# A change to a kernel

A Trainium2 kernel in raw Bass. Each change is traced through the code before it is run; then its result is given, and at the end why.

## The inputs

From the reference program:

~~~python
kernel_name = 'mk_decoder_preln_d1_seqx_r4_3f988f'
~~~

The reference program's inputs, by name, type and shape:

~~~text
x: float32 [4, 512, 512]
ctx_1024: float32 [4, 512, 256]
L0_attn_Wq: float32 [512, 512]
L0_attn_Wk: float32 [512, 512]
L0_attn_Wv: float32 [512, 512]
L0_attn_Wo: float32 [512, 512]
L0_xattn_Wq: float32 [128, 256]
L0_xattn_bq: float32 [128]
L0_xattn_Wk: float32 [128, 256]
L0_xattn_bk: float32 [128]
L0_ffn_gate_W_packed: int32 [4096, 256]
L0_ffn_gate_scales: float32 [4096, 16]
L0_ffn_up_W_packed: int32 [4096, 256]
L0_ffn_up_scales: float32 [4096, 16]
L0_ffn_down_W_packed: int32 [512, 2048]
L0_ffn_down_scales: float32 [512, 128]
~~~

## The kernel

This version passes the check below. Parts that the changes do not touch are left out, as marked.

~~~python
from contextlib import ExitStack
import numpy as np
import concourse.bass as bass
from concourse import mybir
F32 = mybir.dt.float32
F16 = mybir.dt.float16
I32 = mybir.dt.int32
U32 = mybir.dt.uint32
I16 = mybir.dt.int16
U8 = mybir.dt.uint8
ALU = mybir.AluOpType
ACT = mybir.ActivationFunctionType
AX = mybir.AxisListType
RMAX = bass.bass_isa.ReduceOp.max
P = 128
B, T, D = 4, 512, 512
HEADS, DH = 16, 32
C, DX = 256, 128
F = 4096
QBLOCK = 32
TT = T // P
KT = D // P
HG = HEADS // 4
UNITS = HG * TT
NB = F // 256
HALF = 768
EPS = 1e-5
XS = 2.0 ** 11
QS = 2.0 ** -18
# ... lines 30 to 36 left out
class Steps:
    def __init__(self, eng, sem, base, per):
        self.eng, self.sem, self.base, self.per, self.k = eng, sem, base, per, 0
    def mark(self, ins):
        ins.then_inc(self.sem, 1)
        self.k += 1
    def settle(self):
        self.eng.wait_ge(self.sem, self.base + self.k)
    def end(self):
        assert self.k == self.per, (self.k, self.per)
def decoder_layer(nc, x, ctx_1024, Wq, Wk, Wv, Wo, xWq, xbq, xWk, xbk, gate_p, gate_s, up_p, up_s, down_p, down_s, out):
    with ExitStack() as ctx:
        def sem(name):
            return ctx.enter_context(nc.semaphore(name))
        def psum(name, shape, dt):
            return ctx.enter_context(nc.psum_tensor(name, shape, dt))
        def keep(name, shape, dt):
# ... lines 54 to 59 stand in the diff
        fac = keep("fac", [P, 7], F32)
        ifac = keep("ifac", [P, 7], F32)
        col = keep("col", [P, 12], F32)
        C_EXP, C_NEXP, C_O, C_G, C_I, C_OUT, C_SG, C_SU, C_SD = (col[:, i:i + 1] for i in range(9))
        tmpc = keep("tmpc", [P, 4], F32)
        first = ExitStack()
        def sb(name, shape, dt):
            return first.enter_context(nc.sbuf_tensor(name, shape, dt))
        stack = sb("stack", [P, 2, HEADS, T], F16)
        w_raw = stack[:].rearrange("p a h t -> p (a h t)").bitcast(F32).rearrange("p (w k n) -> p w k n", w=4, k=KT)
        w_split = sb("w_split", [P, 2, 4, KT, D], F16)
        xn = sb("xn", [P, TT, D], F32)
        xt = sb("xt", [P, 2, KT, T], F16)
        qk = sb("qk", [P, 4, 2, T], F16)
        V = sb("V", [P, TT, D], F32)
        v_tail = sb("v_tail", [P, 2, D], F32)
        prob = sb("prob", [P, 2, 4, T], F32)
        prob_t = sb("prob_t", [P, 2, 4, T], F32)
        o_t = sb("o_t", [P, 2, HG, T], F16)
        att_t = sb("att_t", [P, 2, KT, T], F16)
        c_in = sb("c_in", [P, TT, C], F32)
        c_t = prob_t[:, 0, 0:2, :]
        qk_x = prob_t[:, 1, 0:2, :]
        e_p = prob[:, 0, :, :]
# ... lines 84 to 89 stand in the diff
        ones = V[:].rearrange("p t d -> p (t d)")[:, 0:5 * P]
        o_raw = o_t[:].rearrange("p a h t -> p (a h t)").bitcast(F32)
        gs_in = o_raw[:, 0:1024].rearrange("p (i n k) -> p i n k", i=2, k=D // QBLOCK)
        ds_in = o_raw[:, 1024:1536].rearrange("p (t k) -> p t k", t=KT)
        gu_st = [prob[0:16].rearrange("p a j t -> p (a j t)"), prob_t[0:16].rearrange("p a j t -> p (a j t)")]
        d_st = v_tail[:, 0]
        most = sb("most", [P, 7], F32)
        most_all = sb("most_all", [P, 7], F32)
        expo = sb("expo", [P, 2, 7], I32)
        pk_in = sb("pk_in", [P, 6, C], I32)
        pk_16 = sb("pk_16", [P, 6, C], F16)
        pk_t = sb("pk_t", [P, 2, HALF], I16)
        st6 = sb("st6", [P, TT, 6], F32)
        mv = sb("mv", [P, TT, 2], F32)
        var = sb("var", [P, TT], F32)
        rs = sb("rs", [P, 2, TT], F32)
# ... lines 106 to 113 stand in the diff
        first.close()
        second = ExitStack()
        def sb2(name, shape, dt):
            return second.enter_context(nc.sbuf_tensor(name, shape, dt))
        ring = sb2("ring", [P, 2, 8, 2, HALF], F16)
        xf = sb2("xf", [P, 2, 2, KT, T], F16)
        pk_in2 = sb2("pk_in2", [P, 2, HALF], I16)
        sc_in = sb2("sc_in", [P, 2, HALF], F32)
        bits = sb2("bits", [P, 2, HALF // 2], U32)
        codes = sb2("codes", [P, 2, HALF // 2], U32)
        w_full = sb2("w_full", [P, 2, HALF], F32)
        g_sb = sb2("g_sb", [P, 2, T], F32)
# ... lines 126 to 132 left out
        ld_w, ld_s, ld_x0, ld_x, ld_small = (sem(n) for n in ("ld_w", "ld_s", "ld_x0", "ld_x", "ld_small"))
        ld_ctx, ld_pk = sem("ld_ctx"), sem("ld_pk")
        const_ones, const_done = sem("const_ones"), sem("const_done")
        most_done, all_done, fac_step = sem("most_done"), sem("all_done"), sem("fac_step")
        w_hi, w_lo = sem("w_hi"), sem("w_lo")
        st_full, st_out, st_stored = sem("st_full"), sem("st_out"), sem("st_stored")
        xw_full, xw_done = sem("xw_full"), sem("xw_done")
        ln_step = [sem(f"ln{i}_step") for i in range(3)]
        ln_done = [sem(f"ln{i}_done") for i in range(3)]
        spread_full = [sem(f"spread{i}_full") for i in range(3)]
        spread_hi = [sem(f"spread{i}_hi") for i in range(3)]
        spread_lo = [sem(f"spread{i}_lo") for i in range(3)]
# ... lines 145 to 152 stand in the diff
            sem(n) for n in ("en_full", "en_max", "en_exp", "en_step", "att_full", "att_hi", "att_lo"))
        pk_conv, pk_full, pk_out0, pk_out1, pk_stored = (sem(n) for n in ("pk_conv", "pk_full", "pk_out0", "pk_out1", "pk_stored"))
        xf_stored = sem("xf_stored")
        in_pk, in_xf = [sem("in_pk0"), sem("in_pk1")], [sem("in_xf0"), sem("in_xf1")]
        dq_step, dq_full, dq_hi, dq_lo = (sem(n) for n in ("dq_step", "dq_full", "dq_hi", "dq_lo"))
        g_full, u_full, g_out, sq_out, cube_out, th_out = (sem(n) for n in ("g_full", "u_full", "g_out", "sq_out", "cube_out", "th_out"))
        gel_out, int_out, hid_hi, hid_lo, down_done, acc_full, acc_out = (
# ... lines 160 to 167 stand in the diff
            eng.sem_inc(passed, 1)
        def walk(body):
            def run(eng):
                with eng.Fori(0, B - 1) as n:
                    body(n, False)
                body(B - 1, True)
            return run
# ... lines 175 to 180 stand in the diff
            for i, src in enumerate((gate_s, up_s)):
                sp.dma_start(gs_in[:, i].rearrange("p (n r) k -> p n (r k)", r=2),
                             src.rearrange("(n p r) k -> p n (r k)", p=P, r=2)).then_inc(ld_s, 16)
            sp.dma_start(ds_in[:], down_s.rearrange("(t p) k -> p t k", p=P)).then_inc(ld_s, 16)
            for i, (w, bv) in enumerate(((xWq, xbq), (xWk, xbk))):
                sp.dma_start(xw[:, i], w).then_inc(ld_small, 16)
                sp.dma_start(xb[:, i:i + 1], bv.rearrange("(p a) -> p a", a=1)).then_inc(ld_small, 16)
            for b in range(1, B):
                sp.dma_start(X[:, b * TT:(b + 1) * TT, :], x[b].rearrange("(t p) d -> p t d", p=P)).then_inc(ld_x, 16)
            def load_ctx(n):
                if not isinstance(n, int) or n > 0:
                    sp.wait_ge(ct_full, n * 2)
# ... lines 193 to 206 stand in the diff
                for kk in range(2):
                    hb, piece = (0, kk) if i == 0 else (kk, 2 * (1 - kk))
                    dst = scale_t.rearrange("(n a) k c -> k n a c", a=2)[:, :, hb, 256 * piece:256 * piece + 256]
                    sp.dma_start(dst, gu_st[i][8 * kk:8 * kk + 8, :].rearrange("k (n c) -> k n c", n=NB)).then_inc(st_stored, 16)
            sp.wait_ge(st_out, 17)
# ... lines 212 to 241 stand in the diff
                sp.dma_start(pk_in2[:, slot], packed_t[bass.ds(hb, 1)].rearrange("a p c -> p (a c)")).then_inc(in_pk[ready], 16)
                rows = scale_t[bass.ds(hb, 1)]
                sp.dma_start(sc_in[:, slot], bass.AP(rows.tensor, rows.offset, [[HALF, 8], [0, 16], [1, HALF]])).then_inc(in_pk[ready], 16)
            def load_xf(b, slot, ready):
                sp.dma_start(xf[:, slot].rearrange("p a k t -> p (a k t)"),
                             xf_dram[bass.ds(b, 1)].rearrange("a p c -> p (a c)")).then_inc(in_xf[ready], 16)
            load_xf(0, 0, 0)
            for hb in range(4):
                if hb >= 2:
                    sp.wait_ge(dq_full, hb - 1)
                load_half(hb, hb % 2, hb % 2)
            def mlp_loads(i2, odd, dequant, nxt):
# ... lines 254 to 274 left out
            sp.wait_ge(out_stored, 16 * B)
        @block.gpsimd
        def _(pool):
            nc.gpsimd.memset(ones[:], 1.0).then_inc(const_ones, 1)
            pool.wait_ge(const_ones, 1)
            nc.gpsimd.affine_select(out=mask[:], in_=ones[:], compare_op=ALU.is_ge, fill=0.0, base=3 * P,
                                    pattern=[[-1, 5 * P]], channel_multiplier=1).then_inc(const_done, 1)
            nc.gpsimd.affine_select(out=ident[:], in_=ones[:, 0:P], compare_op=ALU.is_equal, fill=0.0, base=0,
# ... lines 283 to 288 stand in the diff
                pool.wait_ge(v_out, n * TT + TT)
                nc.gpsimd.tensor_tensor(v_tail[:, 1], V[:, 2], V[:, 3], ALU.add).then_inc(vt_step, 1)
                pool.wait_ge(vt_step, n * 2 + 1)
                nc.gpsimd.tensor_tensor(v_tail[:, 0], v_tail[:, 1], V[:, 1], ALU.add).then_inc(vt_step, 1)
# ... lines 293 to 307 stand in the diff
            def three(o, lhs, rhs, first, stop):
                pe.matmul(o, lhs(0), rhs(0), start=first, stop=False)
                pe.matmul(o, lhs(0), rhs(1), start=False, stop=False)
                return pe.matmul(o, lhs(1), rhs(0), start=False, stop=stop)
            def spread(st, n, banks):
                for k in range(KT):
                    for t in range(TT):
                        if st < 2:
                            src = xn[:, t, P * k:P * k + P]
                        else:
                            src = xn[:, t, 256 * (k // 2) + k % 2:256 * (k // 2) + 256:2]
                        mm = pe.transpose(bank[banks + k][:, P * t:P * t + P], src, ident[:])
                    mm.then_inc(spread_full[st], 1)
            def qkv(n):
                pe.wait_ge(spread_lo[0], n * KT + KT)
                for g in range(12):
                    bk = bank[g % 4]
                    if g >= 4:
                        pe.wait_ge(qk_lo, n * 8 + min(g - 3, 8))
                    for k in range(KT):
                        if g < 8:
                            w, c = g % 2, g // 2
                            mm = three(bk[:], lambda a: w_split[:, a, w, k, P * c:P * c + P], lambda a: xt[:, a, k, :], k == 0, k == KT - 1)
                        else:
# ... lines 332 to 381 stand in the diff
                    mm.then_inc(wo_full, 1)
            def mix(n):
                pe.wait_ge(spread_lo[1], n * KT + KT)
                pe.wait_ge(att_lo, n * KT + KT)
                for t in range(TT):
                    for k in range(KT):
                        mm = three(bank[t][:], lambda a: xt[:, a, k, P * t:P * t + P], lambda a: att_t[:, a, k, :], k == 0, k == KT - 1)
                    mm.then_inc(mix_full, 1)
            def context(n):
                pe.wait_ge(ld_ctx, n * 16 + 16)
                for cc in range(2):
                    for t in range(TT):
                        mm = pe.transpose(bank[4 + cc][:, P * t:P * t + P], c_in[:, t, P * cc:P * cc + P], ident[:])
                    mm.then_inc(ct_full, 1)
                pe.wait_ge(ct_done, n * 2 + 2)
                for i in range(2):
                    for cc in range(2):
                        mm = pe.matmul(bank[6 + i][:], xw_t[:, cc, i, :], c_t[:, cc, :], start=(cc == 0), stop=(cc == 1))
                    mm.then_inc(qkx_full, 1)
# ... lines 401 to 403 left out
                pe.wait_ge(en_step, n * 5 + 5)
                for k in range(KT):
# ... lines 406 to 427 stand in the diff
                    if i > 0:
                        pe.wait_ge(st_out, q + 1)
                    for e in range(4):
                        mm = pe.transpose(bank[q][0:16, P * e:P * e + P], gs_in[:, i, 4 * q + e, :], ident[:])
                    mm.then_inc(st_full, 1)
            pe.wait_ge(st_out, 9)
            for t in range(KT):
                mm = pe.transpose(bank[0][:, P * t:P * t + P], ds_in[:, t, :], ident[:])
            mm.then_inc(st_full, 1)
            pe.wait_ge(ld_small, 64)
            pe.wait_ge(st_out, 10)
            for cc in range(2):
                for i in range(2):
                    mm = pe.transpose(bank[1][:, 256 * cc + P * i:256 * cc + P * i + P], xw[:, i, P * cc:P * cc + P], ident[:])
            mm.then_inc(xw_full, 1)
# ... lines 443 to 447 left out
            qkv(0)
            pe.wait_ge(v_out, TT)
# ... lines 450 to 466 stand in the diff
                    qkv(n + 1)
                    pe.wait_ge(v_out, (n + 2) * TT)
# ... lines 469 to 471 left out
                if not last:
                    pe.wait_ge(x2_done, n * TT + TT)
                    context(n + 1)
                    pe.wait_ge(en_exp, (n + 2) * TT)
# ... lines 476 to 486 stand in the diff
                g4 = 4 * ((it // 4) % 2)
                nbl, r = s // 2, s % 2
# ... lines 489 to 492 left out
                for which in range(2):
                    done = (g_full, u_full)[which]
                    bk = bank[2 * (s % 2) + which]
                    if not (isinstance(it, int) and it == 0 and s < 2):
                        pe.wait_ge((sq_out, int_out)[which], 4 * it + s - 1)
                    for k in range(KT):
# ... lines 499 to 508 left out
                        mm = three(bk[:], w, lambda a: xf[:, par, a, k, :], k == 0, k == KT - 1)
                    mm.then_inc(done, 1)
            def down(it, par, s):
# ... lines 512 to 521 left out
                for t in range(TT):
                    mm = three(bank[4 + t][:], lambda a: hid[:, s % 2, a, P * t:P * t + P], w, s == 0, s == 3)
# ... lines 524 to 540 left out
        def _(act):
            def spread_heads(st, n, banks):
                for k in range(KT):
                    act.wait_ge(spread_full[st], n * KT + k + 1)
                    nc.scalar.activation(xt[:, 0, k, :], bank[banks + k][:], ACT.Copy, scale=XS).then_inc(spread_hi[st], 1)
            def qkv_heads(n):
                for g in range(12):
# ... lines 548 to 575 stand in the diff
                    nc.scalar.copy(c_t[:, cc, :], bank[4 + cc][:]).then_inc(ct_done, 1)
                for i in range(2):
                    act.wait_ge(qkx_full, n * 2 + i + 1)
                    nc.scalar.activation(qk_x[:, i, :], bank[6 + i][:], ACT.Identity, bias=xb[:, i:i + 1]).then_inc(qkx_done, 1)
                for m in range(TT):
                    act.wait_ge(en_max, n * TT + m + 1)
                    nc.scalar.activation(e_p[:, m, :], bank[m][:], ACT.Exp, bias=x_nm[:, m:m + 1],
                                         accum_out=x_den[:, m:m + 1]).then_inc(en_exp, 1)
                for k in range(KT):
                    act.wait_ge(att_full, n * KT + k + 1)
                    nc.scalar.copy(att_t[:, 0, k, :], bank[4 + k][:]).then_inc(att_hi, 1)
# ... lines 587 to 590 left out
            for i in range(2):
                for q in range(8):
                    act.wait_ge(st_full, 8 * i + q + 1)
                    nc.scalar.activation(gu_st[i][:, 512 * q:512 * q + 512], bank[q][0:16, :], ACT.Copy,
                                         scale=(C_SG, C_SU)[i][0:16]).then_inc(st_out, 1)
# ... lines 596 to 598 left out
            nc.scalar.copy(xw_t[:].rearrange("p a b c -> p (a b c)"), bank[1][:]).then_inc(xw_done, 1)
# ... lines 600 to 602 left out
            act.wait_ge(st_stored, 16 * (4 + NB))
            context(0)
            def body(n, last):
# ... lines 606 to 608 left out
                    exp(n, 0, j)
                for u in range(UNITS):
# ... lines 611 to 639 stand in the diff
                nc.scalar.copy(ring[:, 0, slot] if isinstance(slot, int) else ring[:, 0, bass.ds(slot, 1)].rearrange("p a b c -> p (a b) c"),
                               w_full[:]).then_inc(dq_hi, 1)
            def gate(it, s):
                q = s % 2
                step = 4 * it + s
                early = isinstance(it, int) and it == 0 and s < 2
# ... lines 646 to 648 left out
                nc.scalar.activation(g_sb[:, q], bank[2 * q][:], ACT.Copy, scale=C_G).then_inc(g_out, 1)
                if not early:
                    act.wait_ge(cube_out, step - 1)
                nc.scalar.activation(sq[:, q], bank[2 * q][:], ACT.Square, scale=C_G).then_inc(sq_out, 1)
                act.wait_ge(cube_out, step + 1)
                nc.scalar.activation(th[:, q], cube[:, q], ACT.Tanh, scale=GELU_A * GELU_B).then_inc(th_out, 1)
                act.wait_ge(int_out, step + 1)
                if not early:
                    act.wait_ge(down_done, step - 1)
                nc.scalar.copy(hid[:, q, 0], inter[:, q]).then_inc(hid_hi, 1)
            def iteration(it, deq, nxt):
                for s in range(4):
                    if s < 3:
                        gate(it, s + 1)
# ... lines 663 to 670 stand in the diff
            gate(0, 0)
            iteration(0, True, True)
# ... lines 673 to 678 left out
        def _(dve):
            def norm(st, n):
                steps = Steps(dve, ln_step[st], n * LN_STEPS, LN_STEPS)
                tile = lambda t: X[:, t, :] if isinstance(t, int) else X[:, bass.ds(t, 1), :].rearrange("p a d -> p (a d)")
# ... lines 683 to 705 left out
            def spread_tails(st, n, banks):
                for k in range(KT):
                    dve.wait_ge(spread_hi[st], n * KT + k + 1)
                    nc.vector.scalar_tensor_tensor(xt[:, 1, k, :], bank[banks + k][:], XS, xt[:, 0, k, :],
                                                   ALU.mult, ALU.subtract).then_inc(spread_lo[st], 1)
            def qkv_tails(n):
                for g in range(8):
                    dve.wait_ge(qk_hi, n * 8 + g + 1)
                    nc.vector.scalar_tensor_tensor(qk[:, g % 4, 1, :], bank[g % 4][:], QS, qk[:, g % 4, 0, :],
# ... lines 715 to 753 stand in the diff
                    at = n * TT + t
                    xv = X[:, at, :] if isinstance(at, int) else X[:, bass.ds(at, 1), :].rearrange("p a d -> p (a d)")
                    nc.vector.scalar_tensor_tensor(xv, bank[banks + t][:], factor, xv, ALU.mult, ALU.add).then_inc(done, 1)
                alone(dve, done, n * TT + TT)
            def context(n):
# ... lines 759 to 762 left out
                nc.vector.reciprocal(x_rden[:], x_den[:]).then_inc(en_step, 1)
                dve.wait_ge(en_step, n * 5 + 1)
                for m in range(TT):
                    nc.vector.tensor_scalar(e_p[:, m, :], e_p[:, m, :], x_rden[:, m:m + 1], AS, ALU.mult, ALU.mult).then_inc(en_step, 1)
# ... lines 767 to 812 left out
            steps.mark(nc.vector.tensor_tensor(C_OUT, tmpc[:, 0:1], r(SD), ALU.mult))
            steps.settle()
            steps.end()
            for w in range(4):
                dve.wait_ge(w_hi, w + 1)
                nc.vector.scalar_tensor_tensor(w_split[:, 1, w], w_raw[:, w], fac[:, w:w + 1], w_split[:, 0, w],
                                               ALU.mult, ALU.subtract).then_inc(w_lo, 1)
            spread_tails(0, 0, 0)
            dve.wait_ge(w_lo, 4)
# ... lines 822 to 828 stand in the diff
                    norm(0, n + 1)
                for j in range(4):
                    row_max(n, 0, j)
                    if j > 0:
                        shift(n, 0, j - 1)
# ... lines 834 to 861 stand in the diff
                residual(n, wo_full, 4, C_O, x1_done)
                norm(1, n)
                if not last:
                    qkv_tails(n + 1)
                spread_tails(1, n, 4)
                residual(n, mix_full, 0, 1.0 / (XS * AS), x2_done)
                norm(2, n)
# ... lines 869 to 882 stand in the diff
                dve.wait_ge(in_pk[par], 32 * (hb // 2) + 32)
                words = pk_in2[:, par].bitcast(U32)
# ... lines 885 to 969 left out
~~~

## The check

Each version is built for the chip and then run in the instruction-level simulator with its race detector on. The run must end, and the outputs must be finite and agree with the reference within bounds. A version can fail by a data race, a semaphore race, a deadlock, NaN or inf, wrong values, a read of memory that it has not written, or a refusal by the build. The simulator fills memory that was never written with NaN and refuses most reads of bytes that still belong to an earlier tile.

## Change 1, to the kernel above

~~~diff
--- before.py
+++ after.py
@@ -54,6 +54,7 @@
             return ctx.enter_context(nc.sbuf_tensor(name, shape, dt))
         packed_t = nc.dram_tensor("packed_t", (2 * NB, P, HALF), I16, kind="Internal").ap()
         scale_t = nc.dram_tensor("scale_t", (2 * NB, 8, HALF), F32, kind="Internal").ap()
+        qk_dram = nc.dram_tensor("qk_dram", (2, 2, D, T), F16, kind="Internal").ap()
         xf_dram = nc.dram_tensor("xf_dram", (B, P, 2 * KT * T), F16, kind="Internal").ap()
         bank = [psum(f"bank{i}", [P, 512], F32) for i in range(8)]
         X = keep("X", [P, B * TT, D], F32)
@@ -84,6 +85,9 @@
         xw = sb("xw", [P, 2, C], F32)
         xw_t = sb("xw_t", [P, 2, 2, DX], F32)
         xb = sb("xb", [P, 2], F32)
+        o_sum = sb("o_sum", [P, T], F32)
+        r_den = sb("r_den", [P, 2, P], F32)
+        counts = sb("counts", [P, 3, 32], F32)
         mask = sb("mask", [P, 5 * P], F32)
         ident = sb("ident", [P, P], F32)
         ident16 = sb("ident16", [P, P], F16)
@@ -106,8 +110,6 @@
         rsi = sb("rsi", [P, TT], I32)
         mx = sb("mx", [P, 2, 4], F32)
         nmx = sb("nmx", [P, 2, 4], F32)
-        den = sb("den", [P, 2, 4], F32)
-        rden = sb("rden", [P, 2, 4], F32)
         x_nm = sb("x_nm", [P, 4], F32)
         x_den = sb("x_den", [P, 4], F32)
         x_rden = sb("x_rden", [P, 4], F32)
@@ -145,8 +147,8 @@
         qkv_full, qk_hi, qk_lo, v_out, vt_step = (sem(n) for n in ("qkv_full", "qk_hi", "qk_lo", "v_out", "vt_step"))
         stacked = [sem(f"stacked{i}") for i in range(4)]
         s_full, max_done, shift_done, exp_done = (sem(n) for n in ("s_full", "max_done", "shift_done", "exp_done"))
-        den_step, norm_done, t_full = sem("den_step"), sem("norm_done"), sem("t_full")
-        pt_act, pt_dve, av_done, o_hi, o_lo = (sem(n) for n in ("pt_act", "pt_dve", "av_done", "o_hi", "o_lo"))
+        qk_in, t_full = [sem(f"qk_in{i}") for i in range(4)], sem("t_full")
+        pt_act, pt_dve, av_done, o_step, o_hi, o_lo = (sem(n) for n in ("pt_act", "pt_dve", "av_done", "o_step", "o_hi", "o_lo"))
         wo_full, x1_done, mix_full, x2_done = (sem(n) for n in ("wo_full", "x1_done", "mix_full", "x2_done"))
         ct_full, ct_done, qkx_full, qkx_done = (sem(n) for n in ("ct_full", "ct_done", "qkx_full", "qkx_done"))
         en_full, en_max, en_exp, en_step, att_full, att_hi, att_lo = (
@@ -160,8 +162,7 @@
             sem(n) for n in ("gel_out", "int_out", "hid_hi", "hid_lo", "down_done", "acc_full", "acc_out"))
         out_stored, passed = sem("out_stored"), sem("passed")
         LN_STEPS = 4 + 4 + 3 + 9
-        DEN_STEPS = {0: 2, 1: 2, 2: 1, 3: 1}
-        UNIT_DEN = [sum(DEN_STEPS[v % TT] for v in range(u)) for u in range(UNITS + 1)]
+        ROWS = 4 * UNITS
         wide = [min(T, (i + 2) * P) for i in range(TT)]
         def alone(eng, sem, value):
             eng.wait_ge(sem, value)
@@ -175,6 +176,7 @@
         block = ctx.enter_context(nc.Block())
         @block.sync
         def _(sp):
+            sp.sem_inc(xf_stored, 16)
             sp.dma_start(X[:, 0:TT, :], x[0].rearrange("(t p) d -> p t d", p=P)).then_inc(ld_x0, 16)
             for w, src in enumerate((Wq, Wk, Wv, Wo)):
                 sp.dma_start(w_raw[:, w], src.rearrange("(k p) n -> p k n", p=P)).then_inc(ld_w, 16)
@@ -193,14 +195,20 @@
                 sp.dma_start(c_in[:], ctx_1024[n].rearrange("(t p) c -> p t c", p=P) if isinstance(n, int)
                              else ctx_1024[bass.ds(n, 1)].rearrange("a (t p) c -> p (a t) c", p=P)).then_inc(ld_ctx, 16)
             def stack_heads(n):
+                def fetch(g):
+                    c, which = g // 2, g % 2
+                    sp.wait_ge(qk_in[g % 4], n * 32 + 16 * (g // 4) + 16)
+                    for part in range(4):
+                        hl = part % 2 if which == 0 else part // 2
+                        sp.dma_start(stack[32 * part:32 * part + 32, which, 4 * c:4 * c + 4, :],
+                                     qk_dram[which, hl, P * c:P * c + P, :].rearrange("(j d) t -> d j t", d=DH)).then_inc(stacked[g % 4], 16)
                 for g in range(2 * HG):
                     c, which = g // 2, g % 2
                     sp.wait_ge(qk_lo, n * 2 * HG + g + 1)
-                    for j in range(4):
-                        for part in range(4):
-                            hl = part % 2 if which == 0 else part // 2
-                            sp.dma_start(stack[32 * part:32 * part + 32, which, 4 * c + j, :],
-                                         qk[32 * j:32 * j + 32, g % 4, hl, :]).then_inc(stacked[g % 4], 16)
+                    sp.dma_start(qk_dram[which, :, P * c:P * c + P, :].rearrange("a p t -> p a t"), qk[:, g % 4]).then_inc(qk_in[g % 4], 16)
+                    if g > 0:
+                        fetch(g - 1)
+                fetch(2 * HG - 1)
             load_ctx(0)
             for i in range(2):
                 sp.wait_ge(st_out, 8 * (i + 1))
@@ -212,30 +220,34 @@
             for nb in range(NB):
                 sp.dma_start(scale_t[2 * nb + 1, :, 256:768], d_st[8 * nb:8 * nb + 8, :]).then_inc(st_stored, 16)
             stack_heads(0)
+            def load_packed(nb):
+                for i, src in enumerate((gate_p, up_p)):
+                    rows = src.rearrange("(n p r) w -> n p r w", p=P, r=2)
+                    sp.dma_start(pk_in[:, 2 * i:2 * i + 2, :], rows[bass.ds(nb, 1)].rearrange("a p r w -> p (a r) w")).then_inc(ld_pk, 16)
+                cols = down_p.rearrange("(t p) (n w) -> n p t w", p=P, w=P)
+                sp.dma_start(pk_in[:, 4:6, :].rearrange("p a (b w) -> p (a b) w", w=P),
+                             cols[bass.ds(nb, 1)].rearrange("a p t w -> p (a t) w")).then_inc(ld_pk, 16)
             def body(n, last):
-                if not last:
-                    load_ctx(n + 1)
-                    stack_heads(n + 1)
+                first_nb = n * (NB // B)
+                load_packed(first_nb)
                 for r in range(NB // B):
-                    nb = n * (NB // B) + r
-                    if r > 0 or not isinstance(n, int) or n > 0:
-                        pass
-                    sp.wait_ge(pk_conv, nb)
-                    for i, src in enumerate((gate_p, up_p)):
-                        rows = src.rearrange("(n p r) w -> n p r w", p=P, r=2)
-                        sp.dma_start(pk_in[:, 2 * i:2 * i + 2, :], rows[bass.ds(nb, 1)].rearrange("a p r w -> p (a r) w")).then_inc(ld_pk, 16)
-                    cols = down_p.rearrange("(t p) (n w) -> n p t w", p=P, w=P)
-                    sp.dma_start(pk_in[:, 4:6, :].rearrange("p a (b w) -> p (a b) w", w=P),
-                                 cols[bass.ds(nb, 1)].rearrange("a p t w -> p (a t) w")).then_inc(ld_pk, 16)
+                    nb = first_nb + r
+                    if r + 1 < NB // B:
+                        sp.wait_ge(pk_conv, nb + 1)
+                        load_packed(nb + 1)
                     sp.wait_ge(pk_out0, nb + 1)
                     sp.dma_start(packed_t[bass.ds(2 * nb, 1)].rearrange("a p c -> p (a c)"), pk_t[:, 0]).then_inc(pk_stored, 16)
                     sp.wait_ge(pk_out1, nb + 1)
                     sp.dma_start(packed_t[bass.ds(2 * nb + 1, 1)].rearrange("a p c -> p (a c)"), pk_t[:, 1]).then_inc(pk_stored, 16)
+                sp.wait_ge(pk_stored, 32 * (first_nb + NB // B))
+                if not last:
+                    load_ctx(n + 1)
+                    stack_heads(n + 1)
                 sp.wait_ge(spread_lo[2], (n + 1) * KT)
                 sp.dma_start(xf_dram[bass.ds(n, 1)].rearrange("a p c -> p (a c)"),
                              xt[:].rearrange("p a k t -> p (a k t)")).then_inc(xf_stored, 16)
             walk(body)(sp)
-            sp.wait_ge(xf_stored, 16 * B)
+            sp.wait_ge(xf_stored, 16 * B + 16)
             sp.wait_ge(pk_stored, 16 * 2 * NB)
             sp.wait_ge(st_stored, 16 * (4 + NB))
             def load_half(hb, slot, ready):
@@ -283,6 +295,8 @@
                                     pattern=[[-1, P]], channel_multiplier=1).then_inc(const_done, 1)
             nc.gpsimd.affine_select(out=ident16[:], in_=ones[:, 0:P], compare_op=ALU.is_equal, fill=0.0, base=0,
                                     pattern=[[-1, P]], channel_multiplier=1).then_inc(const_done, 1)
+            for i in range(3):
+                nc.gpsimd.memset(counts[:, i, :], 1.0 + i).then_inc(const_done, 1)
             pool.wait_ge(most_done, 7)
             nc.gpsimd.partition_all_reduce(most_all[:], most[:], P, RMAX).then_inc(all_done, 1)
             def value_sums(n):
@@ -293,15 +307,16 @@
             pool.wait_ge(st_stored, 16 * (4 + NB))
             value_sums(0)
             def body(n, last):
-                if not last:
-                    value_sums(n + 1)
                 for r in range(NB // B):
                     nb = n * (NB // B) + r
-                    pool.wait_ge(ld_pk, (nb + 1) * 48)
-                    alone(pool, pk_full, 2 * nb)
+                    if r > 0:
+                        pool.wait_ge(pk_full, 2 * nb)
+                    alone(pool, ld_pk, (nb + 1) * 48)
                     nc.gpsimd.tensor_copy(pk_16[:].rearrange("p a w -> p (a w)"),
                                           pk_in[:].rearrange("p a w -> p (a w)").bitcast(U8)
                                           .rearrange("p (c four) -> p c four", four=4)[:, :, 0]).then_inc(pk_conv, 1)
+                if not last:
+                    value_sums(n + 1)
             walk(body)(pool)
         @block.tensor
         def _(pe):
@@ -332,50 +347,55 @@
                             s = g - 8
                             mm = three(bk[:], lambda a: xt[:, a, k, P * s:P * s + P], lambda a: w_split[:, a, 2, k, :], k == 0, k == KT - 1)
                     mm.then_inc(qkv_full, 1)
-            def scores(n, u):
+            def scores(n, u, j):
                 hg, i = u // TT, u % TT
-                if i == 0:
+                if i == 0 and j == 0:
                     for g in (2 * hg, 2 * hg + 1):
-                        pe.wait_ge(stacked[g % 4], n * 512 + 256 * (g // 4) + 256)
-                for j in range(4):
-                    if u > 0:
-                        pe.wait_ge(exp_done, n * 4 * UNITS + 4 * (u - 1) + j + 1)
-                    h = 4 * hg + j
-                    pe.matmul(bank[j][:, 0:wide[i]], stack[:, 0, h, P * i:P * i + P], stack[:, 1, h, 0:wide[i]],
-                              start=True, stop=True).then_inc(s_full, 1)
-            def turn(n, u):
+                        pe.wait_ge(stacked[g % 4], n * 128 + 64 * (g // 4) + 64)
+                if u > 0:
+                    pe.wait_ge(exp_done, n * ROWS + 4 * (u - 1) + j + 1)
+                h = 4 * hg + j
+                pe.matmul(bank[j][:, 0:wide[i]], stack[:, 0, h, P * i:P * i + P], stack[:, 1, h, 0:wide[i]],
+                          start=True, stop=True).then_inc(s_full, 1)
+            def turn(n, u, j):
                 i = u % TT
-                for j in range(4):
-                    pe.wait_ge(norm_done, n * 4 * UNITS + 4 * u + j + 1)
-                    if j < 2 and u == 0:
-                        pass
-                    elif j == 1:
-                        pe.wait_ge(pt_dve, n * UNITS + u)
-                    elif j == 0:
+                pe.wait_ge(exp_done, n * ROWS + 4 * u + j + 1)
+                if j >= 2:
+                    pe.wait_ge(pt_act, n * 3 * UNITS + 3 * u + j - 1)
+                elif u > 0:
+                    if j == 0:
                         pe.wait_ge(pt_act, n * 3 * UNITS + 3 * u)
                     else:
-                        pe.wait_ge(pt_act, n * 3 * UNITS + 3 * u + j - 1)
-                    for k in range(wide[i] // P):
-                        mm = pe.transpose(bank[4 + j % 2][:, P * k:P * k + P], prob[:, u % 2, j, P * k:P * k + P], ident[:])
-                    mm.then_inc(t_full, 1)
+                        pe.wait_ge(pt_dve, n * UNITS + u)
+                    if i == 0:
+                        pe.wait_ge((pk_out0, pk_out1)[j], n * (NB // B) + u // TT)
+                for k in range(wide[i] // P):
+                    mm = pe.transpose(bank[4 + j % 2][:, P * k:P * k + P], prob[:, u % 2, j, P * k:P * k + P], ident[:])
+                mm.then_inc(t_full, 1)
             def values(n, u):
                 hg, i = u // TT, u % TT
                 pe.wait_ge(pt_act, n * 3 * UNITS + 3 * u + 3)
                 pe.wait_ge(pt_dve, n * UNITS + u + 1)
                 if u == 0:
                     pe.wait_ge(vt_step, n * 2 + 2)
-                if i == 0 and hg >= 2:
-                    pe.wait_ge(o_lo, n * HG + hg - 1)
+                if u >= 2:
+                    pe.wait_ge(o_step, n * 2 * UNITS + 2 * u - 2)
                 blocks = wide[i] // P
-                for k in range(blocks):
-                    v = v_tail[:, i, :] if i < 2 and k == blocks - 1 else V[:, k, :]
-                    for j in range(4):
-                        h = 4 * hg + j
-                        mm = pe.matmul(bank[6 + hg % 2][32 * j:32 * j + 32, P * i:P * i + P], v[:, DH * h:DH * h + DH],
-                                       prob_t[:, u % 2, j, P * k:P * k + P], start=(k == 0), stop=(k == blocks - 1))
+                out_bank = bank[6 + u % 2]
+                for what in range(2):
+                    for k in range(blocks):
+                        beyond = k == blocks - 1 and i < TT - 1
+                        v = v_tail[:, i, :] if beyond and i < 2 else V[:, k, :]
+                        for j in range(4):
+                            h = 4 * hg + j
+                            lhs = v[:, DH * h:DH * h + DH] if what == 0 else counts[:, TT - 2 - i if beyond else 0, :]
+                            mm = pe.matmul(out_bank[32 * j:32 * j + 32, P * what:P * what + P], lhs,
+                                           prob_t[:, u % 2, j, P * k:P * k + P], start=(k == 0), stop=(k == blocks - 1))
                 mm.then_inc(av_done, 1)
             def out_proj(n):
                 pe.wait_ge(o_lo, n * HG + HG)
+                pe.wait_ge(pk_out0, (n + 1) * (NB // B))
+                pe.wait_ge(pk_out1, (n + 1) * (NB // B))
                 for t in range(TT):
                     for k in range(KT):
                         mm = three(bank[4 + t][:], lambda a: o_t[:, a, k, P * t:P * t + P], lambda a: w_split[:, a, 3, k, :], k == 0, k == KT - 1)
@@ -406,22 +426,22 @@
                     for m in range(TT):
                         mm = pe.transpose(bank[4 + k][:, P * m:P * m + P], e_p[:, m, P * k:P * k + P], ident[:])
                     mm.then_inc(att_full, 1)
-            def repack(n):
-                for r in range(NB // B):
-                    nb = n * (NB // B) + r
-                    pe.wait_ge(pk_conv, nb + 1)
-                    for half in range(2):
-                        use = 2 * r + half
-                        if use >= 4:
-                            pe.wait_ge((pk_out0, pk_out1)[half], nb - 1)
-                        bk = bank[use % 4][:].bitcast(F16)
-                        tiles = [[(0, 0), (1, 0)], [(0, 1), (1, 1)], [(2, 0), (3, 0)]] if half == 0 else \
-                                [[(2, 1), (3, 1)], [(4, 0), (4, 1)], [(5, 0), (5, 1)]]
-                        for q in range(3):
-                            for e, (a, w) in enumerate(tiles[q]):
-                                mm = pe.transpose(bk[:, 256 * q + P * e:256 * q + P * e + P], pk_16[:, a, P * w:P * w + P], ident16[:])
-                        mm.then_inc(pk_full, 1)
-            pe.wait_ge(const_done, 3)
+            def repack(n, r):
+                nb = n * (NB // B) + r
+                pe.wait_ge(pk_conv, nb + 1)
+                for half in range(2):
+                    if half == 0:
+                        pe.wait_ge(pt_act, n * 3 * UNITS + 3 * (TT * r + 3) + 3)
+                    else:
+                        pe.wait_ge(pt_dve, n * UNITS + TT * r + 4)
+                    bk = bank[4 + half][:].bitcast(F16)
+                    tiles = [[(0, 0), (1, 0)], [(0, 1), (1, 1)], [(2, 0), (3, 0)]] if half == 0 else \
+                            [[(2, 1), (3, 1)], [(4, 0), (4, 1)], [(5, 0), (5, 1)]]
+                    for q in range(3):
+                        for e, (a, w) in enumerate(tiles[q]):
+                            mm = pe.transpose(bk[:, 256 * q + P * e:256 * q + P * e + P], pk_16[:, a, P * w:P * w + P], ident16[:])
+                    mm.then_inc(pk_full, 1)
+            pe.wait_ge(const_done, 6)
             pe.wait_ge(ld_s, 48)
             for i in range(2):
                 for q in range(8):
@@ -450,17 +470,21 @@
             context(0)
             def body(n, last):
                 pe.wait_ge(att_lo, n * KT + KT)
-                scores(n, 0)
+                for j in range(4):
+                    scores(n, 0, j)
                 for u in range(UNITS):
-                    if u + 1 < UNITS:
-                        scores(n, u + 1)
-                    if u > 0:
-                        values(n, u - 1)
-                    turn(n, u)
+                    for j in range(4):
+                        if u + 1 < UNITS:
+                            scores(n, u + 1, j)
+                        if j == 2 and u > 0:
+                            values(n, u - 1)
+                        turn(n, u, j)
+                    if u % TT == TT - 1:
+                        repack(n, u // TT)
                 values(n, UNITS - 1)
                 if not last:
                     pe.wait_ge(ln_done[0], n + 2)
-                    pe.wait_ge(exp_done, (n + 1) * 4 * UNITS)
+                    pe.wait_ge(exp_done, (n + 1) * ROWS)
                     spread(0, n + 1, 0)
                 out_proj(n)
                 if not last:
@@ -476,11 +500,8 @@
                     pe.wait_ge(att_lo, (n + 2) * KT)
                 else:
                     pe.wait_ge(x2_done, n * TT + TT)
-                repack(n)
                 pe.wait_ge(ln_done[2], n + 1)
                 spread(2, n, 4)
-                pe.wait_ge(pk_out0, (n + 1) * (NB // B))
-                pe.wait_ge(pk_out1, (n + 1) * (NB // B))
                 pe.wait_ge(spread_lo[2], (n + 1) * KT)
             walk(body)(pe)
             def gate_up(it, par, s):
@@ -548,28 +569,34 @@
                     act.wait_ge(qkv_full, n * 12 + g + 1)
                     if g < 8:
                         if g >= 4:
-                            act.wait_ge(stacked[g % 4], n * 512 + 256)
+                            act.wait_ge(qk_in[g % 4], n * 32 + 16)
                         elif not isinstance(n, int) or n > 0:
-                            act.wait_ge(stacked[g % 4], n * 512)
+                            act.wait_ge(qk_in[g % 4], n * 32)
                         nc.scalar.activation(qk[:, g % 4, 0, :], bank[g % 4][:], ACT.Copy, scale=QS).then_inc(qk_hi, 1)
                     else:
                         nc.scalar.copy(V[:, g - 8, :], bank[g % 4][:]).then_inc(v_out, 1)
             def exp(n, u, j):
                 i = u % TT
-                act.wait_ge(shift_done, n * 4 * UNITS + 4 * u + j + 1)
+                act.wait_ge(shift_done, n * ROWS + 4 * u + j + 1)
                 if u >= 2:
-                    act.wait_ge(t_full, n * 4 * UNITS + 4 * (u - 2) + j + 1)
-                nc.scalar.activation(prob[:, u % 2, j, 0:wide[i]], bank[j][:, 0:wide[i]], ACT.Exp, bias=nmx[:, u % 2, j:j + 1],
-                                     scale=C_EXP, accum_out=den[:, u % 2, j:j + 1]).then_inc(exp_done, 1)
+                    act.wait_ge(t_full, n * ROWS + 4 * (u - 2) + j + 1)
+                nc.scalar.activation(prob[:, u % 2, j, 0:wide[i]], bank[j][:, 0:wide[i]], ACT.Exp,
+                                     bias=nmx[:, u % 2, j:j + 1]).then_inc(exp_done, 1)
             def turned(n, u, j):
                 i = u % TT
-                act.wait_ge(t_full, n * 4 * UNITS + 4 * u + j + 1)
+                act.wait_ge(t_full, n * ROWS + 4 * u + j + 1)
                 if u >= 2:
                     act.wait_ge(av_done, n * UNITS + u - 1)
                 nc.scalar.copy(prob_t[:, u % 2, j, 0:wide[i]], bank[4 + j % 2][:, 0:wide[i]]).then_inc(pt_act, 1)
             def out_head(n, hg):
-                act.wait_ge(av_done, n * UNITS + 4 * hg + 4)
-                nc.scalar.activation(o_t[:, 0, hg, :], bank[6 + hg % 2][:], ACT.Copy, scale=QS).then_inc(o_hi, 1)
+                act.wait_ge(o_step, n * 2 * UNITS + 8 * hg + 8)
+                nc.scalar.copy(o_t[:, 0, hg, :], o_sum[:]).then_inc(o_hi, 1)
+            def repacked(n, r):
+                nb = n * (NB // B) + r
+                act.wait_ge(pk_full, 2 * nb + 1)
+                if r > 0:
+                    act.wait_ge(pk_stored, 32 * nb)
+                nc.scalar.copy(pk_t[:, 0], bank[4][:].bitcast(F16)[:, 0:HALF]).then_inc(pk_out0, 1)
             def context(n):
                 for cc in range(2):
                     act.wait_ge(ct_full, n * 2 + cc + 1)
@@ -611,29 +638,25 @@
                     for j in range(4):
                         if u + 1 < UNITS:
                             exp(n, u + 1, j)
-                        if j > 0:
-                            turned(n, u, j - 1)
-                    if u > 0 and u % 4 == 0:
-                        out_head(n, u // 4 - 1)
+                        if j < 3:
+                            turned(n, u, j)
+                    if u % TT == TT - 1:
+                        repacked(n, u // TT)
+                    if u % TT == 1 and u > TT:
+                        out_head(n, u // TT - 1)
                 out_head(n, HG - 1)
                 if not last:
-                    if not isinstance(n, int) or n > 0:
-                        act.wait_ge(xf_stored, n * 16)
+                    act.wait_ge(xf_stored, n * 16 + 16)
                     spread_heads(0, n + 1, 0)
                     qkv_heads(n + 1)
-                elif B > 1:
-                    act.wait_ge(xf_stored, n * 16)
+                else:
+                    act.wait_ge(xf_stored, n * 16 + 16)
                 spread_heads(1, n, 4)
                 if not last:
                     context(n + 1)
-                for r in range(NB // B):
-                    nb = n * (NB // B) + r
-                    act.wait_ge(pk_full, 2 * nb + 1)
-                    act.wait_ge(pk_stored, 32 * nb)
-                    nc.scalar.copy(pk_t[:, 0], bank[2 * r % 4][:].bitcast(F16)[:, 0:HALF]).then_inc(pk_out0, 1)
                 spread_heads(2, n, 4)
             walk(body)(act)
-            act.wait_ge(xf_stored, 16 * B)
+            act.wait_ge(xf_stored, 16 * B + 16)
             act.wait_ge(pk_stored, 16 * 2 * NB)
             def dequant(hb, slot):
                 act.wait_ge(dq_full, hb + 1)
@@ -663,8 +686,8 @@
                     elif nxt:
                         gate(it + 1, 0)
                     if s == 0 and deq:
-                        if not isinstance(it, int) or it >= 4:
-                            act.wait_ge(down_done, 4 * (it // 4) * 4)
+                        if not isinstance(it, int) or it > 0:
+                            act.wait_ge(down_done, 4 * it)
                         dequant(it + 4, (it + 4) % 8)
             for hb in range(4):
                 dequant(hb, hb)
@@ -715,39 +738,39 @@
                                                    ALU.mult, ALU.subtract).then_inc(qk_lo, 1)
             def row_max(n, u, j):
                 i = u % TT
-                alone(dve, s_full, n * 4 * UNITS + 4 * u + j + 1)
+                alone(dve, s_full, n * ROWS + 4 * u + j + 1)
                 nc.vector.tensor_tensor_reduce(out=bank[j][:, 0:wide[i]], in0=bank[j][:, 0:wide[i]],
-                                               in1=mask[:, P * (3 - i):P * (3 - i) + wide[i]], scale=1.0,
+                                               in1=mask[:, P * (3 - i):P * (3 - i) + wide[i]], scale=C_EXP,
                                                scalar=0.0 if i < TT - 1 else NEG, op0=ALU.mult, op1=ALU.max,
                                                accum_out=mx[:, u % 2, j:j + 1]).then_inc(max_done, 1)
             def shift(n, u, j):
-                dve.wait_ge(max_done, n * 4 * UNITS + 4 * u + j + 1)
-                nc.vector.tensor_scalar(nmx[:, u % 2, j:j + 1], mx[:, u % 2, j:j + 1], C_NEXP, None, ALU.mult).then_inc(shift_done, 1)
-            def recip(n, u):
-                i = u % TT
-                base = n * UNIT_DEN[UNITS] + UNIT_DEN[u]
-                dve.wait_ge(exp_done, n * 4 * UNITS + 4 * u + 4)
-                beyond = T - wide[i]
-                if DEN_STEPS[i] == 2:
-                    nc.vector.scalar_tensor_tensor(den[:, u % 2, :], prob[:, u % 2, :, wide[i] - 1], float(beyond), den[:, u % 2, :],
-                                                   ALU.mult, ALU.add).then_inc(den_step, 1)
-                    dve.wait_ge(den_step, base + 1)
-                nc.vector.reciprocal(rden[:, u % 2, :], den[:, u % 2, :]).then_inc(den_step, 1)
-                dve.wait_ge(den_step, base + DEN_STEPS[i])
-            def normalise(n, u, j):
-                w = wide[u % TT]
-                nc.vector.tensor_scalar(prob[:, u % 2, j, 0:w], prob[:, u % 2, j, 0:w], rden[:, u % 2, j:j + 1], None,
-                                        ALU.mult).then_inc(norm_done, 1)
+                dve.wait_ge(max_done, n * ROWS + 4 * u + j + 1)
+                nc.vector.tensor_scalar(nmx[:, u % 2, j:j + 1], mx[:, u % 2, j:j + 1], -1.0, None, ALU.mult).then_inc(shift_done, 1)
             def turned(n, u):
                 i = u % TT
-                dve.wait_ge(t_full, n * 4 * UNITS + 4 * u + 4)
+                dve.wait_ge(t_full, n * ROWS + 4 * u + 4)
                 if u >= 2:
                     dve.wait_ge(av_done, n * UNITS + u - 1)
                 nc.vector.tensor_copy(prob_t[:, u % 2, 3, 0:wide[i]], bank[5][:, 0:wide[i]]).then_inc(pt_dve, 1)
+            def divide(n, u):
+                hg, i = u // TT, u % TT
+                dve.wait_ge(av_done, n * UNITS + u + 1)
+                nc.vector.reciprocal(r_den[:, u % 2, :], bank[6 + u % 2][:, P:2 * P]).then_inc(o_step, 1)
+                if i == 0 and hg > 0:
+                    dve.wait_ge(o_hi, n * HG + hg)
+                    dve.wait_ge(o_lo, n * HG + hg)
+                dve.wait_ge(o_step, n * 2 * UNITS + 2 * u + 1)
+                nc.vector.scalar_tensor_tensor(o_sum[:, P * i:P * i + P], bank[6 + u % 2][:, 0:P], QS, r_den[:, u % 2, :],
+                                               ALU.mult, ALU.mult).then_inc(o_step, 1)
             def out_tail(n, hg):
                 dve.wait_ge(o_hi, n * HG + hg + 1)
-                nc.vector.scalar_tensor_tensor(o_t[:, 1, hg, :], bank[6 + hg % 2][:], QS, o_t[:, 0, hg, :],
-                                               ALU.mult, ALU.subtract).then_inc(o_lo, 1)
+                nc.vector.tensor_tensor(o_t[:, 1, hg, :], o_sum[:], o_t[:, 0, hg, :], ALU.subtract).then_inc(o_lo, 1)
+            def repacked(n, r):
+                nb = n * (NB // B) + r
+                dve.wait_ge(pk_full, 2 * nb + 2)
+                if r > 0:
+                    dve.wait_ge(pk_stored, 32 * nb)
+                nc.vector.tensor_copy(pk_t[:, 1], bank[5][:].bitcast(F16)[:, 0:HALF]).then_inc(pk_out1, 1)
             def residual(n, full, banks, factor, done):
                 for t in range(TT):
                     dve.wait_ge(full, n * TT + t + 1)
@@ -822,7 +845,7 @@
             qkv_tails(0)
             context(0)
             context_tails(0)
-            dve.wait_ge(const_done, 3)
+            dve.wait_ge(const_done, 6)
             dve.wait_ge(ld_x, 16 * (B - 1))
             def body(n, last):
                 if not last:
@@ -834,28 +857,25 @@
                 shift(n, 0, 3)
                 for u in range(UNITS):
                     nxt = u + 1 < UNITS
-                    if u > 0:
-                        turned(n, u - 1)
-                    if nxt:
-                        row_max(n, u + 1, 0)
-                        row_max(n, u + 1, 1)
-                        shift(n, u + 1, 0)
-                    recip(n, u)
-                    normalise(n, u, 0)
-                    normalise(n, u, 1)
-                    if nxt:
-                        row_max(n, u + 1, 2)
-                        shift(n, u + 1, 1)
-                    normalise(n, u, 2)
-                    if nxt:
-                        row_max(n, u + 1, 3)
-                        shift(n, u + 1, 2)
-                    normalise(n, u, 3)
+                    for j in range(4):
+                        if nxt:
+                            row_max(n, u + 1, j)
+                            if j > 0:
+                                shift(n, u + 1, j - 1)
+                        if u > 0 and j == 0:
+                            turned(n, u - 1)
+                            if u % TT == 0:
+                                repacked(n, u // TT - 1)
+                        if u > 1 and j == 2:
+                            divide(n, u - 2)
+                            if u % TT == 1 and u > TT:
+                                out_tail(n, u // TT - 1)
                     if nxt:
                         shift(n, u + 1, 3)
-                    if u > 0 and u % 4 == 0:
-                        out_tail(n, u // 4 - 1)
                 turned(n, UNITS - 1)
+                repacked(n, HG - 1)
+                divide(n, UNITS - 2)
+                divide(n, UNITS - 1)
                 out_tail(n, HG - 1)
                 if not last:
                     spread_tails(0, n + 1, 0)
@@ -869,14 +889,9 @@
                 if not last:
                     context(n + 1)
                     context_tails(n + 1)
-                for r in range(NB // B):
-                    nb = n * (NB // B) + r
-                    dve.wait_ge(pk_full, 2 * nb + 2)
-                    dve.wait_ge(pk_stored, 32 * nb)
-                    nc.vector.tensor_copy(pk_t[:, 1], bank[(2 * r + 1) % 4][:].bitcast(F16)[:, 0:HALF]).then_inc(pk_out1, 1)
                 spread_tails(2, n, 4)
             walk(body)(dve)
-            dve.wait_ge(xf_stored, 16 * B)
+            dve.wait_ge(xf_stored, 16 * B + 16)
             dve.wait_ge(pk_stored, 16 * 2 * NB)
             def dequant(hb, slot, par):
                 steps = Steps(dve, dq_step, hb * 6, 6)
~~~

### Trace

1. The hunks in order:
 - `qk_dram` is added in DRAM. `o_sum`, `r_den` and `counts` are added in SBUF; `den` and `rden` are removed.
 - Semaphores `qk_in[4]` and `o_step` are added; `den_step` and `norm_done` go. `ROWS = 32*2 = 64`.
 - sync: `sem_inc(xf_stored, 16)` comes first; `stack_heads` goes through DRAM; `load_packed` runs before stacking; the xf wait is 16*B+16.
 - pool: `counts` memsets are added; `alone` moves from `pk_full` to `ld_pk`; `value_sums` comes last.
 - PE: `scores` and `turn` work per row, `values` adds a counts product, `repack(n, r)` uses banks 4 and 5, and `const_done` is waited to 6.
 - ACT: the `qk_in` waits, `exp` without scale, `out_head`, `repacked`, and the dequant wait `down_done >= 4*it`.
 - DVE: `row_max` scaled by `C_EXP`, `shift` by -1, `divide`, `out_tail`, `repacked`.

2. Units: `HG = 4`, `TT = 4`, `UNITS = 16`, so `ROWS = 64`. Each unit makes four `s_full`, `exp_done` and `t_full`. `NB//B = 4` repacks per batch match `u//TT` in 0..3. No count mismatch.

3. Row max: `out=bank[j]`, `scale=C_EXP`, op0 mult. The result is bank*mask*C_EXP, written back to the bank, and exp then applies only the bias `-mx`. Previously the scale was applied in exp, so the values agree. Are masked scores 0? The mask is 0 or 1, so they stay 0, as before. `C_EXP` as scale is a `[P,1]` pointer, while `scalar=0.0` is an immediate. `ifac` fills `C_EXP` before body (the Steps end). Is the max accumulation applied after scale? The old form multiplied in0*in1*scale and then reduced by op1. With a positive factor both orders match. Whether the instruction accepts a pointer scale rests on its builder; the Trainium skill says a scalar operand may be an immediate or `[P,1]`.

4. Tail columns: for i<3 the width is (i+2)*128, and its last block is fully masked, so each row there holds exp(-mx). The total denominator is the sum over real columns plus count*exp(-mx). For i=0 the blocks are 0 and 1; block 1 stands for blocks 1, 2 and 3, so weight 3. `counts[:, TT-2-i]` for i=0 is index 2, value 3.0. For i=1 it is index 1, value 2, for blocks 2 and 3. For i=2, index 0, value 1, for block 3. For i=3 `beyond` is false, index 0. The values use `v_tail[:,0]` for i=0 (V1+V2+V3), `v_tail[:,1]` for i=1, and V[3] for i=2. Correct.

5. The counts product: out partitions 32j, columns P..2P, lhs `[128,32]` of ones. It puts the denominator for each query column on 32 partitions. `r_den[:, u%2]` has shape `[P,P]`. Then `bank[...][:,0:P]*QS*r_den` is right. It reads one PSUM input and one SBUF input.

6. PSUM flags in `values`: for what=0, groups j write different quadrants with start at k=0, so only one group is open per quadrant. For what=1 the start clears the bits of the whole bank there, but the what=0 group is finished and data stays. Closed.

7. Bank 6+u%2 reuse: `values(n,u)` waits `o_step >= 32n+2u-2`, which is `divide(u-2)` complete (2(u-1)). For u=0 and 1 at n>0, banks 6 and 7 were used by `out_proj` (4..7), then mix and context. PE waited before `att_lo`, `en_exp` and x-tail work. Between batches, `spread(2, n, 4)` uses 4..7 and PE waits `spread_lo[2]` in the body. Closed.

8. Does DVE deadlock? In DVE order at u, j=0: `row_max(u+1,0)`, `turned(u-1)` needing `t_full 4(u-1)+4`, then `repacked(u//4-1)` when u%4==0, needing `pk_full`. PE at u-1=3: scores(4,j), turn(3,j), then `repack(0)`. Repack waits `pt_act 3*3+3=12` and `pt_dve 4`. DVE `turned(3)` comes at u=4, j=0, after `row_max(4,*)` (done in u=3) and `row_max(5,0)`, which needs `s_full` of scores(5,0). PE issues scores(5,0) only in its u=4 loop, after `repack(n,0)`. Repack half 1 waits `pt_dve >= 4`, which is `turned(3)`.

9. The suspicion from step 8 is whether DVE's `row_max(n, u+1, j)` at u=4, j=0 really precedes `turned(3)`. The printed body is `for j: if nxt: row_max(n,u+1,j) ...; if u > 0 and j == 0: turned(n,u-1)`. At u=4, `row_max(5,0)` executes `alone(dve, s_full, 64n+4*5+0+1 = 21)`. PE's scores: the four initial ones give 4, and u=0..3 add 16 more, making 20. The 21st is in PE u=4, j=0, after `if u % TT == TT-1: repack(n, 0)` at u=3. So DVE waits for `s_full` 21, PE waits in repack for `pt_dve` 4, and `pt_dve` 4 comes only from DVE's `turned(3)`, queued behind that row_max.10. Could another path release it? PE is in order: `repack` half 0 passes on `pt_act 12`, then half 1 blocks on `pt_dve >= 4`. `turn(3,3)` was issued, so `t_full` 16 arrives, but DVE is not there yet: `turned(0)`, `(1)` and `(2)` ran at u=1, 2 and 3, giving `pt_dve = 3`. Nothing else printed increments `pt_dve`, and nothing but `scores` increments `s_full`. The last trip differs: at u=15 `nxt` is false and `turned(15)` comes right after the loop, so r=3 would be free, but r=0 stops first. The cycle closes in the first batch.

11. Other places, briefly.
 - `qk_dram` reuse: `fetch(g)` waits `qk_in` 32n+16*(g//4)+16, and each g adds 16, so its bytes have landed. Slot reuse of `qk` waits the same `qk_in`. Rewriting `qk_dram` for n+1 comes after PE consumption through the `qk_lo` chain and earlier `stacked` waits.
 - `counts` reaches `const_done` 6, waited by PE and DVE.
 - ACT at u=3: `turned(3,0..2)`, then `repacked(0)` on `pk_full` 1, which half 0 gives. `out_head` is not reached before the stall.
 - Space grows by about 3.4 KiB of SBUF and is not decisive. The Trainium skill (SBUF page) gives about 208 KiB usable, and the total cannot be formed.
 - `down_done >= 4*it` is stricter than before and late; for it≥1 it follows the earlier downs, whose order is in unprinted lines.

12. Weighing: the wait cycle is certain on every schedule and comes before any output. PE in `repack(0,0)` needs `turned(0,3)`, and DVE holds that behind `row_max(0,5,0)`, which needs `scores(0,5,0)` from PE after the repack. Other engines cannot break it. A build refusal over the pointer scale would come earlier but is only possible. The forecast is a hang.

Verdict before the run: it deadlocks (chance of passing: 4 in 100).

### Result

The version deadlocked.

~~~text
DeadlockException: Deadlock detected!
simulate(): machine quiescent with 17 timeline(s) still parked — deadlock:
  Core 0: DVE waits for PE, PE waits for DVE.
  The program has branches, so an instruction said to be still to come may never run.
  Core 0: DVE is stuck at I-7453 (EventSemaphore, just before kernel.py:742): s_full (Sem143) is 20 and must be >= 21. PE I-915 (Matmult, kernel.py:358) adds 1 on each pass of its loop, and PE is stuck in that loop at I-1206; 127 more instructions would add to it.
  Core 0: PE is stuck at I-1206 (Matmult, kernel.py:442): pt_dve (Sem153) is 3 and must be >= 4. DVE I-7343 (TensorCopy, kernel.py:754) adds 1 on each pass of its loop, and DVE is stuck in that loop at I-7453; 31 more instructions would add to it.
  Core 0: ACT is stuck at I-5913 (EventSemaphore, just before kernel.py:583): shift
~~~

## Trying a fix

Steps 8 to 10 found it: `s_full` 20 of 21 is DVE in `row_max(0, 5, 0)`, `pt_dve` 3 of 4 is PE in `repack(0, 0)`. The ACT line is cut. The same slip awaits at u=5: `out_tail` waits for `out_head`, queued behind `exp(6, 2)`, which needs a later `shift`.

~~~diff
--- before.py
+++ after.py
@@ -199,4 +199,6 @@
                     c, which = g // 2, g % 2
                     sp.wait_ge(qk_in[g % 4], n * 32 + 16 * (g // 4) + 16)
+                    if g >= 4:
+                        sp.wait_ge(stacked[g % 4], n * 128 + 64)
                     for part in range(4):
                         hl = part % 2 if which == 0 else part // 2
@@ -859,16 +861,16 @@
                     nxt = u + 1 < UNITS
                     for j in range(4):
+                        if u > 0 and j == 0:
+                            turned(n, u - 1)
+                            if u % TT == 0:
+                                repacked(n, u // TT - 1)
                         if nxt:
                             row_max(n, u + 1, j)
                             if j > 0:
                                 shift(n, u + 1, j - 1)
-                        if u > 0 and j == 0:
-                            turned(n, u - 1)
-                            if u % TT == 0:
-                                repacked(n, u // TT - 1)
                         if u > 1 and j == 2:
+                            if u % TT == 2 and u > TT:
+                                out_tail(n, u // TT - 1)
                             divide(n, u - 2)
-                            if u % TT == 1 and u > TT:
-                                out_tail(n, u // TT - 1)
                     if nxt:
                         shift(n, u + 1, 3)
~~~

`turned(3)` now precedes `row_max(5, 0)`, releasing `repack`. `out_tail(0)` moves to u=6, after every `shift` that ACT needs and before `divide(4)` overwrites `o_sum`. A hidden semaphore race is suspected, of `fetch(g + 4)` beside `fetch(g)`, since the change dropped ACT's wait; sync now waits for the first 64. No space is added. Left-out lines remain the main risk, so a pass is likely. Chance of passing: 77 in 100.

The patched version passed the check.

The run confirms the patched version in the simulator; it was not run on a chip. The second hunk, on DVE, cures the cycle and keeps the interleaving, though its two moves were not tested separately. The `fetch` hunk is not proven: no run showed "A hidden semaphore race", and the message concerned other semaphores.

## Why change 1 failed

Each engine runs its queue in order, so a wait must not stand ahead of work that its own release needs. The printed loops break this rule twice: `row_max` stands ahead of `turned`, and `out_tail` stands ahead of a `shift`. Before the change, `turned` preceded `row_max`, `repack` followed all units, and `out_tail` followed the last `shift` of its trip.

A chip would hang too: the Trainium skill's page Debugging Trainium Hangs names unsatisfiable semaphore waits as a cause.

The trace in hindsight. The forecast was right, and steps 9 and 10 decided it. Step 7 is false in "used by `out_proj` (4..7), then mix and context": `mix` writes `bank[t]`, banks 0 to 3, so it does not touch banks 6 and 7. Step 7 also closed the reuse of those banks between batches without counts. Step 1's "`ROWS = 32*2 = 64`" has a false derivation: the code is `4 * UNITS`, 4 times 16, also 64. Step 5's "lhs `[128,32]` of ones" is false for the last block at i=0 and i=1, where `counts` holds 3 and 2, as step 4 says.

The trace did not test `out_tail` against `out_head` and missed the second cycle. Step 11 rested partly on left-out lines for `down_done`, and it did not ask whether the increments of `fetch(g + 4)` on `stacked` are ordered after those of `fetch(g)`. The result settles that the build took the pointer `scale=C_EXP`, and the patched version passed with it.

To carry over. When work is interleaved into an in-order loop on several engines, list for each new or moved wait the instruction that satisfies it, and check that nothing queued ahead of that instruction waits, directly or through another engine, on work behind that wait. After the first cycle is found, test the other moved waits, since it can hide another.
